# A change to a kernel

A Trainium2 kernel in raw Bass. Each change is traced through the code before it is run; then its result is given, and at the end why.

## The inputs

The reference program's inputs, by name, type and shape:

~~~text
x: float32 [3125, 64]
src: int32 [103125]
dst: int32 [103125]
edge_attr_64: float32 [103125, 64]
edge_weight: float32 [103125]
L1_gnn_W: float32 [64, 64]
L1_gnn_b: float32 [64]
L2_gnn_u: float32 [1, 64]
L2_gnn_W1: float32 [128, 128]
L2_gnn_b1: float32 [128]
L2_gnn_W2: float32 [128, 64]
L2_gnn_b2: float32 [64]
L3_gnn_u: float32 [1, 16]
L3_gnn_W1a: float32 [128, 64]
L3_gnn_b1a: float32 [64]
L3_gnn_W1b: float32 [64, 64]
L3_gnn_b1b: float32 [64]
L3_gnn_W2a: float32 [128, 64]
L3_gnn_b2a: float32 [64]
L3_gnn_W2b: float32 [64, 64]
L3_gnn_b2b: float32 [64]
~~~

## The kernel

This version passes the check below. Parts that the changes do not touch are left out, as marked.

~~~python
from contextlib import ExitStack
import concourse.bass as bass
from concourse import mybir
from concourse.alu_op_type import AluOpType as ALU
F32 = mybir.dt.float32
BF16 = mybir.dt.bfloat16
F16 = mybir.dt.float16
I32 = mybir.dt.int32
U16 = mybir.dt.uint16
ACT = mybir.ActivationFunctionType
AX = mybir.AxisListType
N_NODES, N_EDGES, D = 3125, 103125, 64
NT = 25
NP = N_NODES // NT
EP = 125
ET = N_EDGES // EP
CENTRE = (N_NODES - 1) // 2
EPS = 1e-5
MAGIC = 12582912.0
EA_W = (3 * D + 2) // 2
M_DST, M_KEY, M_W = 0, 1, 2
META = 4
STEP = 8192
ROW = EA_W + META + D
PAD_ROWS = 256
N_ROWS = N_EDGES + PAD_ROWS
WIN = 256
# ... lines 28 to 33 stand in the diff
KW = 640
UNROLL = 5
CHUNK, SUB = 11, 3
HB = 3
def layer_norm_relu(nc, dve, link, sqrt_in, sqrt_out, n_before, tiles, x, h, centred, stat, std):
    x, h, centred, stat, std = x[:, tiles, :], h[:, tiles, 0:D], centred[:, tiles, :], stat[:, tiles], std[:, tiles]
    per_node = lambda t: t.unsqueeze(2).to_broadcast([NP, tiles.stop - tiles.start, D])
    link(nc.vector.tensor_reduce(stat, x, AX.X, ALU.add))
    link(nc.vector.tensor_scalar(stat, stat, 1.0 / D, None, ALU.mult))
    link(nc.vector.tensor_tensor(centred, x, per_node(stat), ALU.subtract))
    link(nc.vector.tensor_tensor(h, centred, centred, ALU.mult))
    link(nc.vector.tensor_reduce(stat, h, AX.X, ALU.add))
    nc.vector.tensor_scalar(stat, stat, 1.0 / D, EPS, ALU.mult, ALU.add).then_inc(sqrt_in, 1)
    dve.wait_ge(sqrt_out, n_before + 1)
    link(nc.vector.reciprocal(std, std))
    link(nc.vector.scalar_tensor_tensor(h, centred, 0.0, per_node(std), ALU.max, ALU.mult))
# ... lines 50 to 57 left out
def linker(engine, sem):
    count = [0]
    def link(ins):
        count[0] += 1
        ins.then_inc(sem, 1)
        engine.wait_ge(sem, count[0])
    return link
def build(nc, x_in, src_in, dst_in, ea_in, ew_in, gW, gb, W1, b1, W2, b2, W1a, b1a, W1b, b1b, W2a, b2a, W2b, b2b,
          c_ident, c_iota, c_key, c_step, c_base, c_adv, c_tri, c_hmask, c_hfold, out):
    ctx = ExitStack()
    with ctx:
        def sb(name, shape, dt=F32):
            return ctx.enter_context(nc.sbuf_tensor(name, shape, dt))
        def dram(name, shape, dt):
            return nc.dram_tensor(name, shape, dt, kind="Internal").ap()
# ... lines 73 to 75 left out
        iota4 = sb("iota4", [128, NP, 4], F16)
        tile_steps = sb("tile_steps", [128, NT])
        tile_bases = sb("tile_bases", [128, NT])
        keys = sb("keys_of_windows", [128, NT, 2, NW, 2], BF16)
# ... lines 80 to 96 left out
        filled = [ctx.enter_context(nc.semaphore(f"filled{i}")) for i in range(NG)]
# ... lines 98 to 112 left out
def prep(nc, g):
    tri, ident, x, h = g["tri"], g["ident"], g["x"], g["h"]
    with ExitStack() as ctx:
        def sb(name, shape, dt=F32):
            return ctx.enter_context(nc.sbuf_tensor(name, shape, dt))
        def ps(name, shape, dt=F32):
            return ctx.enter_context(nc.psum_tensor(name, shape, dt))
        def sem(name):
            return ctx.enter_context(nc.semaphore(name))
# ... lines 122 to 132 left out
        keys, keys16 = sb("keys", [EP, KW]), sb("keys16", [EP, NT], F16)
# ... lines 134 to 157 left out
        ints_in, next_in, ew_in, adv_in, w_in, pad_out, starts_out = (sem(n) for n in (
            "ints_in", "next_in", "ew_in", "adv_in", "w_in", "pad_out", "starts_out"))
        ea_in = [sem(f"ea_in{j}") for j in range(SUB)]
        moved = [sem(f"moved{j}") for j in range(SUB)]
        next_pad, w_zero, exp_done, flag_in, flag_sum, counted, tot_ready, off_ready, off_used, ranked = (sem(n) for n in (
            "next_pad", "w_zero", "exp_done", "flag_in", "flag_sum", "counted", "tot_ready", "off_ready", "off_used", "ranked"))
        tposed, tcopied, q_done, hi_done, row_done, chain, pad_ready, hist_onehots, hist_added, hist_done = (sem(n) for n in (
            "turned", "turned_copied", "q_done", "hi_done", "row_done", "row_chain", "pad_ready", "hist_onehots", "hist_added",
            "hist_done"))
        h75_ready, folded, row_ready, base_ready, rmax_ready, rmax_t, rounds_ready, starts_ready, stored_once, table_chain = (
            sem(n) for n in ("h75_ready", "folded", "row_ready", "base_ready", "rmax_ready", "rmax_t", "rounds_ready",
                             "starts_ready", "stored_once", "table_chain"))
        dch, sqrt_in, sqrt_out = sem("dve_chain_order"), sem("sqrt_in0"), sem("sqrt_out0")
        ea_v = g["ea_in"].rearrange("(i t) d -> i t d", t=ET)
        wa2 = g["wa_bot2"]
        def parts(j, a):
            return rowbuf[j][:].bitcast(BF16)[:, :, a * D:(a + 1) * D]
        with nc.Block() as block:
            @block.sync
            def _(sp):
# ... lines 178 to 182 left out
                sp.dma_start(nxt_i[EP - 1:EP, 0:ET - 1], g["dst_in"][1 + body:N_EDGES].unsqueeze(0)).then_inc(next_in, 16)
                sp.dma_start(ew[:], g["ew_in"].rearrange("(i t) -> i t", t=ET)).then_inc(ew_in, 16)
                for to, of in ((ident[:], g["c_ident"]), (tri[:], g["c_tri"]), (hmask[:], g["c_hmask"]),
                               (hfold[:], g["c_hfold"]), (keys[:], g["c_key"].to_broadcast([EP, KW])),
                               (g["iota4"][:], g["c_iota"].rearrange("o (j s) -> o j s", s=4).to_broadcast([128, NP, 4])),
                               (g["tile_bases"][:], g["c_base"].to_broadcast([128, NT])),
                               (g["tile_steps"][:], g["c_step"].to_broadcast([128, NT])),
                               (x[:], g["x_in"].rearrange("(k i) d -> i k d", i=NP)),
                               (g["b1a_bc"][:], g["b1a"].unsqueeze(0).to_broadcast([EP, D]))):
# ... lines 192 to 196 left out
                on_all = lambda b: b.unsqueeze(0).to_broadcast([NP, D])
                for to, of in ((w["gW"][:], g["gW"]), (w["W1"][:], g["W1"]), (w["W2"][:], g["W2"]),
                               (w["W1a"][:], g["W1a"][0:D, :]), (w["W1b"][0:D, 1, :], g["W1b"]),
                               (w["W1b"][D:D + 1, 1, :], g["b1b"].unsqueeze(0)), (w["W2a"][:], g["W2a"]), (w["W2b"][:], g["W2b"]),
                               (w["b1"][:], g["b1"].unsqueeze(1)), (w["b2a"][:], g["b2a"].unsqueeze(1)),
# ... lines 202 to 205 left out
                with sp.Fori(0, steps_n) as it:
                    for j in range(SUB):
                        sp.wait_ge(row_done, it * SUB + 1)
                        sp.dma_start(ea[j][:], ea_v[:, bass.ds(it * SUB * CHUNK + j * CHUNK, CHUNK), :]).then_inc(ea_in[j], 16)
                sp.wait_ge(pad_ready, 1)
                sp.dma_start(g["rows"][N_EDGES:N_ROWS, :].rearrange("(i j) w -> i j w", j=2), pad[:]).then_inc(pad_out, 16)
                sp.sem_inc(stored_once, 1)
                sp.wait_ge(rounds_ready, 1)
                rounds = sp.value_load(g["rounds_i"][0:1, 0:1], min_val=1, max_val=MAX_ROUNDS)
                with sp.Fori(0, rounds) as r:
                    sp.wait_ge(starts_ready, r + 1)
                    sp.dma_start(g["tab"][bass.ds(r * NT, NT), :], starts_i[:]).then_inc(starts_out, 16)
                    sp.wait_ge(starts_out, r * 16 + 16)
                    sp.sem_inc(stored_once, 1)
# ... lines 220 to 222 left out
            def _(act):
                act.wait_ge(ew_in, 16)
                nc.scalar.activation(ew[:], ew[:], ACT.Exp, scale=-1.0).then_inc(exp_done, 1)
                act.sem_inc(tcopied, 1)
                def step(it, again):
                    for j in range(SUB):
# ... lines 229 to 232 left out
                        nc.scalar.activation(parts(j, 0), ea[j][:], ACT.Copy).then_inc(hi_done, 1)
                        act.wait_ge(tposed, n + 1)
                        act.wait_ge(q_done, n + 1)
                        nc.scalar.activation(ea_t[:, 0:pairs_n - 1, 0:EP], ps_t[:, 0:pairs_n - 1, 0:EP], ACT.Copy)
                        nc.scalar.activation(ea_t[0:D, pairs_n - 1, 0:EP], ps_t[0:D, pairs_n - 1, 0:EP], ACT.Copy).then_inc(tcopied, 1)
                step(0, False)
                with act.Fori(1, steps_n) as it:
# ... lines 240 to 242 left out
            def _(dve):
# ... lines 244 to 257 left out
                dve.sem_inc(row_done, 1)
                dve.sem_inc(counted, 1)
                dve.sem_inc(ranked, 1)
                dve.wait_ge(ints_in, 32)
                def tile_of(tile_f, node_i, centre_to=None):
# ... lines 263 to 265 left out
                    link(nc.vector.tensor_scalar(tile_f, tmp[:], -float(NP // 2), 1.0 / NP, ALU.add, ALU.mult))
# ... lines 267 to 276 left out
                nc.vector.scalar_tensor_tensor(meta[:, :, M_KEY], p_f[:], float(STEP), src_c[:], ALU.mult, ALU.add)
                nc.vector.tensor_copy(p16[:], p_f[:])
                dve.wait_ge(g["consts_in"], 16 * 10)
                nc.vector.tensor_copy(keys16[:], keys[:, 0:NT])
# ... lines 281 to 283 left out
                nc.vector.tensor_scalar(nkeys_f[:], flag[:], float((NT - 1) * fives), float(fives), ALU.mult, ALU.add)
                link(nc.vector.tensor_scalar(mul[:], flag[:], float(NT - 1), 1.0, ALU.mult, ALU.add))
                link(nc.vector.tensor_copy(nkeys_i[:], nkeys_f[0:1, :]))
                link(nc.vector.tensor_scalar(tmp[:], p_f[:], flag[:], None, ALU.mult))
                link(nc.vector.tensor_scalar(scan[:, 0], q_f[:], mul[:], None, ALU.mult))
                link(nc.vector.tensor_tensor(key16[:], tmp[:], scan[:, 0], ALU.add))
                key_steps = dve.value_load(nkeys_i[0:1, 0:1], min_val=fives, max_val=fives * NT)
                with dve.Fori(0, key_steps) as k:
                    for j in range(UNROLL):
                        if j:
                            dve.wait_ge(counted, k * UNROLL + j)
                        nc.vector.tensor_scalar(mask[:, j % 2], key16[:], keys[:, bass.ds(k * UNROLL + j, 1)], 0.0, ALU.is_equal,
                                                ALU.add, accum_out=tot[:, bass.ds(k * UNROLL + j, 1)]).then_inc(counted, 1)
                    dve.wait_ge(counted, k * UNROLL + UNROLL + 1)
                dve.sem_inc(tot_ready, 1)
                dve.wait_ge(exp_done, 1)
                w_parts = meta[:].bitcast(BF16)[:, :, 2 * M_W:2 * M_W + 4]
                nc.vector.memset(w_parts[:, :, 3:4], 0.0)
                link(nc.vector.tensor_copy(w_parts[:, :, 0:1], ew[:].unsqueeze(2)))
                link(nc.vector.tensor_tensor(tmp[:].unsqueeze(2), ew[:].unsqueeze(2), w_parts[:, :, 0:1], ALU.subtract))
                link(nc.vector.tensor_copy(w_parts[:, :, 1:2], tmp[:].unsqueeze(2)))
                link(nc.vector.tensor_tensor(w_parts[:, :, 2:3], tmp[:].unsqueeze(2), w_parts[:, :, 1:2], ALU.subtract))
# ... lines 306 to 308 left out
                link(nc.vector.tensor_tensor_scan(incl[:], ones_w[:, 0:KW], col[:], 0.0, ALU.mult, ALU.add))
# ... lines 310 to 314 left out
                dve.sem_inc(off_used, 1)
                def key_mask(k, j):
                    nc.vector.tensor_scalar(mask[:, j % 2], key16[:], keys[:, bass.ds(k * UNROLL + j, 1)], None,
                                            ALU.is_equal).then_inc(ranked, 1)
                def key_count(k, j):
                    nc.vector.tensor_tensor_scan(scan[:, j % 2], ones_w[:], mask[:, j % 2], off[:, bass.ds(k * UNROLL + j, 1)],
                                                 ALU.mult, ALU.add).then_inc(ranked, 1)
# ... lines 322 to 324 left out
                with dve.Fori(0, key_steps) as k:
# ... lines 326 to 341 left out
                with dve.Fori(0, steps_n) as it:
                    for j in range(SUB):
# ... lines 344 to 346 left out
                        nc.vector.tensor_tensor(rest[:], ea[j][:], parts(j, 0), ALU.subtract).then_inc(chain, 1)
                        nc.vector.tensor_copy(rowbuf[j][:].bitcast(F32)[:, :, EA_W:EA_W + META],
                                              meta[:, bass.ds(tile0, CHUNK), :])
                        dve.wait_ge(chain, n * 3 + 1)
                        nc.vector.tensor_copy(parts(j, 1), rest[:]).then_inc(chain, 1)
                        nc.vector.tensor_copy(posbuf[j][:], pos_i[:, bass.ds(tile0, CHUNK)])
                        dve.wait_ge(chain, n * 3 + 2)
                        nc.vector.tensor_tensor(parts(j, 2), rest[:], parts(j, 1), ALU.subtract).then_inc(chain, 1)
                        dve.wait_ge(chain, n * 3 + 3)
                        dve.wait_ge(q_done, n + 2)
                        nc.vector.tensor_tensor(
                            rowbuf[j][:].bitcast(F32)[:, :, EA_W + META:ROW],
                            ps_q[:].rearrange("p a (b d) -> p (a b) d", d=D)[:, 0:CHUNK, :],
                            g["b1a_bc"][:].unsqueeze(1).to_broadcast([EP, CHUNK, D]), ALU.add).then_inc(row_done, 1)
                    dve.wait_ge(hist_added, it + 1)
                    for out, of in ((oh_q, q16), (oh_p, p16)):
                        last = nc.vector.tensor_tensor(out[:], of[:, bass.ds(it * cols, cols)].unsqueeze(1).to_broadcast([EP, NT, cols]),
                                                       keys16[:].unsqueeze(2).to_broadcast([EP, NT, cols]), ALU.is_equal)
                    last.then_inc(hist_onehots, 1)
                dve.wait_ge(hist_done, 1)
                nc.vector.tensor_tensor(h75[:], ps_hist[:], hmask[:], ALU.mult).then_inc(h75_ready, 1)
# ... lines 368 to 373 left out
                link(nc.vector.tensor_tensor_scan(start[:], ones_w[0:NT, 0:NT], cnt[:], base[:], ALU.mult, ALU.add))
                link(nc.vector.tensor_tensor(start[:], start[:], cnt[:], ALU.subtract))
                link(nc.vector.tensor_tensor(half[:], start[:], ident[0:NT, 0:NT], ALU.mult))
# ... lines 377 to 381 left out
                link(nc.vector.tensor_scalar(half[:], ident[0:NT, 0:NT], -0.5, 1.0, ALU.mult, ALU.add))
                link(nc.vector.tensor_tensor(half[:], half[:], cnt[:], ALU.mult))
# ... lines 384 to 387 left out
                link(nc.vector.tensor_scalar(r_max[:], r_max[:], WIN / 2 - 0.25, 1.0 / WIN, ALU.add, ALU.mult))
# ... lines 389 to 391 left out
                dve.sem_inc(rounds_ready, 1)
                rounds = dve.value_load(g["rounds_i"][0:1, 0:1], min_val=1, max_val=MAX_ROUNDS)
                dve.wait_ge(adv_in, 16)
                with dve.Fori(0, rounds) as r:
# ... lines 396 to 406 left out
            def _(pe):
# ... lines 408 to 415 left out
                pe.sem_inc(q_done, 1)
                pe.sem_inc(hist_added, 1)
                pe.wait_ge(w_in, 32)
                nc.tensor.matmul(ps_hist[:], zeros[:], zeros[:], start=True, stop=False)
                with pe.Fori(0, steps_n) as it:
# ... lines 421 to 448 left out
            def _(pool):
                with pool.Fori(0, steps_n) as it:
                    for j in range(SUB):
                        pool.wait_ge(row_done, it * SUB + j + 2)
                        alone(pool, g)
                        for t in range(CHUNK):
                            nc.gpsimd.indirect_dma_start(
                                g["rows"], bass.IndirectOffsetOnAxis(ap=posbuf[j][:, t:t + 1], axis=0),
# ... lines 457 to 460 left out
def alone(engine, g):
    engine.sem_inc(g["passed"], 1)
def clear(nc, sems):
    for s in sems:
        nc.sync.sem_clear(s)
    nc.all_engine_barrier()
def load_windows(sp, g, name, rnd, window, filled, freed, w0, w1):
    sp.sem_inc(freed, NG)
    with ExitStack() as ctx:
        starts = [ctx.enter_context(sp.register(f"{name}_start{i}")) for i in range(NG)]
        with sp.Fori(0, NT) as q:
            for half in range(2):
                sp.reg_load(starts, g["tab"][bass.ds(rnd * NT + q, 1), half * HALF:half * HALF + NG])
                for i in range(NG):
                    w = half * NG + i
                    at_row = sp.snap(starts[i], min_val=0, max_val=N_EDGES)
                    if w % 2 == 0:
                        sp.wait_ge(freed, q * NG + w // 2 + 1)
                    sp.dma_start(window[:, w, :, :],
                                 g["rows"][bass.ds(at_row, WIN), w0:w1].rearrange("(i j) e -> i j e", j=2)
                                 ).then_inc(filled[w // 2], 16)
def lagged(engine, now, later):
    def outer(q, first):
        for n in range(NG):
            now(q, n)
            for lag, step in later:
                if n >= lag:
                    step(q, n - lag)
                elif not first:
                    step(q - 1, NG + n - lag)
    outer(0, True)
    with engine.Fori(1, NT) as q:
        outer(q, False)
    for n in range(NG, NG + max(lag for lag, _ in later)):
        for lag, step in later:
            if n - lag < NG:
                step(NT - 1, n - lag)
def ring(n):
    return 2 if n == NG - 1 else n % 2
def at(tile, i, n=NP):
    return tile[:, bass.ds(i, 1), 0:n].rearrange("p o c -> p (o c)")
def outer_keys(g, q, kind, w0, w1):
    return g["keys"][:, bass.ds(q, 1), kind, w0:w1, :].rearrange("p o w j -> p (o w) j")
def work_out_keys(nc, g, q, target, source, w0, w1):
    static = min(w1, NT)
    n = static - w0
    base, steps = g["tile_bases"], g["tile_steps"]
    nc.vector.scalar_tensor_tensor(outer_keys(g, q, OF_SRC, w0, static), source[:, 0:n, :], base[:, bass.ds(q, 1)],
                                   steps[:, w0:static].unsqueeze(2).to_broadcast([128, n, 2]), ALU.subtract, ALU.subtract)
    last = nc.vector.tensor_tensor(outer_keys(g, q, OF_DST, w0, static), target[:, 0:n, :],
                                   base[:, w0:static].unsqueeze(2).to_broadcast([128, n, 2]), ALU.subtract)
    if w1 == NW:
        nc.vector.tensor_scalar(outer_keys(g, q, OF_SRC, NT, NW), source[:, n:n + 1, :], base[:, bass.ds(q, 1)],
                                steps[:, bass.ds(q, 1)], ALU.subtract, ALU.subtract)
# ... lines 515 to 528 stand in the diff
        filled = g["filled"]
        freed = ctx.enter_context(nc.semaphore(f"freed_k_{nc.next_id()}"))
        name = f"again{nc.next_id()}"
        with nc.Block() as block:
            @block.sync
            def _(sp):
                load_windows(sp, g, name, rnd, numbers, filled, freed, EA_W, EA_W + 2)
            @block.vector
            def _(dve):
                with dve.Fori(0, NT) as q:
                    for i in range(NG):
                        dve.wait_ge(filled[i], q * 32 + 32)
                    of = numbers[:].bitcast(F32)
                    work_out_keys(nc, g, q, of[:, :, :, M_DST], of[:, :, :, M_KEY], 0, NW).then_inc(freed, NG)
        clear(nc, filled + [freed])
def pass_by_src(nc, g, rnd_count):
    h, agg_t, agg_e, cnt = g["h"], g["agg_t"], g["agg_e"], g["cnt_src"]
    with ExitStack() as ctx:
        def sb(name, shape, dt=F32):
            return ctx.enter_context(nc.sbuf_tensor(name, shape, dt))
# ... lines 549 to 557 stand in the diff
        staged_t, staged_e = sb("staged_t0", [D, NP]), sb("staged_e0", [NP, 3 * D + 1])
        h_diag = sb("h_diag", [NP, D])
        ps_mat = [ctx.enter_context(nc.psum_tensor(f"ps_mat{i}", [NP, 2, NP], F32)) for i in range(3)]
# ... lines 561 to 568 stand in the diff
                @block.sync
                def _(sp):
                    load_windows(sp, g, "src", rnd, window, filled, freed, 0, ROW)
# ... lines 572 to 617 stand in the diff
                        k = q * NG + n
                        pe.wait_ge(copied, k + 3)
                        if n == 0:
                            pe.wait_ge(staged, q + 1)
                        if n == NG - 1:
                            pe.wait_ge(diag_in, q + 1)
                        for w in range(2):
                            first, final = n == 0 and w == 0, n == NG - 1 and w == 1
# ... lines 626 to 632 stand in the diff
                    lagged(pe, build_matrix, [(1, use_matrix)])
# ... lines 634 to 644 stand in the diff
                        k = q * NG + n
                        act.wait_ge(built, k + 1)
                        act.wait_ge(freed, k + NG - 1)
                        nc.scalar.activation(mat[:, ring(n)], ps_mat[ring(n)][:], ACT.Copy).then_inc(copied, 1)
                    def stage(q, n):
                        if n == NG - 1:
                            act.wait_ge(freed, NG + (q + 1) * NG)
                            act.wait_ge(added, q + 1)
                            nc.scalar.activation(staged_t[:], ps_t[:, 0:NP], ACT.Copy)
                            nc.scalar.activation(staged_e[:], ps_e[:, 0:3 * D + 1], ACT.Copy).then_inc(staged, 1)
                    lagged(act, weigh_low, [(1, copy_matrix), (2, stage)])
                @block.gpsimd
                def _(pool):
                    pool.sem_inc(added, 1)
                    pool.sem_inc(staged, 1)
                    with pool.Fori(0, NT) as q:
                        pool.wait_ge(staged, q + 1)
                        alone(pool, g)
                        nc.gpsimd.tensor_copy(h_diag[:], at(h, q, D)).then_inc(diag_in, 1)
                        pool.wait_ge(staged, q + 2)
                        alone(pool, g)
                        nc.gpsimd.tensor_tensor(at(agg_t, q), at(agg_t, q), staged_t[:], ALU.add)
                        for a in range(3):
                            nc.gpsimd.tensor_tensor(at(agg_e, q, D), at(agg_e, q, D), staged_e[:, a * D:(a + 1) * D],
                                                    ALU.add).then_inc(pchain, 1)
                            pool.wait_ge(pchain, q * 3 + a + 1)
# ... lines 671 to 677 stand in the diff
        def sb(name, shape, dt=F32):
# ... lines 679 to 692 stand in the diff
            with nc.Else():
                nc.all_engine_barrier()
            with nc.Block() as block:
# ... lines 696 to 711 stand in the diff
                        k = d * NG + n
                        pe.wait_ge(hots, k + 1)
# ... lines 714 to 721 stand in the diff
                        if n == 0:
                            pe.wait_ge(staged, d)
                        for w in range(2):
                            inner = 2 * n + w if 2 * n + w < NT else d
                            last = nc.tensor.matmul(ps_e[:, 0:3 * D + 1], mat[:, ring(n), w, :], at(hs, inner, 3 * D + 1),
                                                    start=n == 0 and w == 0, stop=n == NG - 1 and w == 1)
                        last.then_inc(freed, 1)
                    lagged(pe, build_matrix, [(1, use_matrix)])
                @block.scalar
                def _(act):
                    act.sem_inc(copied, 2)
                    def copy_matrix(d, n):
                        k = d * NG + n
                        act.wait_ge(built, k + 1)
                        act.wait_ge(freed, k + NG - 1)
                        nc.scalar.activation(mat[:, ring(n)], ps_mat[ring(n)][:], ACT.Copy).then_inc(copied, 1)
                    def stage(d, n):
                        if n == NG - 1:
                            act.wait_ge(freed, NG + (d + 1) * NG)
                            act.wait_ge(added, d + 1)
                            nc.scalar.activation(staged_e[:], ps_e[:, 0:3 * D + 1], ACT.Copy).then_inc(staged, 1)
                    lagged(act, copy_matrix, [(1, stage)])
                @block.gpsimd
                def _(pool):
                    pool.sem_inc(added, 1)
                    with pool.Fori(0, NT) as d:
                        pool.wait_ge(staged, d + 1)
                        alone(pool, g)
                        for a in range(3):
                            nc.gpsimd.tensor_tensor(at(agg, d, D), at(agg, d, D), staged_e[:, a * D:(a + 1) * D],
                                                    ALU.add).then_inc(pchain, 1)
                            pool.wait_ge(pchain, d * 3 + a + 1)
# ... lines 754 to 760 stand in the diff
        def sb(name, shape, dt=F32):
            return ctx.enter_context(nc.sbuf_tensor(name, shape, dt))
        def sem(name):
            return ctx.enter_context(nc.semaphore(name))
        window = sb("window3", [128, NW, 2, ROW], I32)
        iota_f = sb("iota_f", [128, NP])
        by_src = sb("by_src3", [128, NG, 4, NP])
        by_dst = sb("by_dst3", [128, NG, NP, 4], BF16)
        turned = sb("turned3", [NP, 3, 4, 128], BF16)
        pre, msg = sb("pre3", [128, 3, 4, D]), sb("msg3", [128, 3, 4, D])
        staged_t = sb("staged_t3", [D, NP])
        ident_b = sb("ident_b", [128, 128], BF16)
        ps_turn = [ctx.enter_context(nc.psum_tensor(f"ps_turn{i}", [NP, 4, 128], BF16)) for i in range(3)]
        ps_p = [ctx.enter_context(nc.psum_tensor(f"ps_p{i}", [128, 4, D], F32)) for i in range(3)]
        ps_t = ctx.enter_context(nc.psum_tensor("ps_msg_t", [D, 512], F32))
        filled = g["filled"]
        freed, hots, turned_s, copied, gathered, pre_done, msg_done, staged, added = (sem(n) for n in (
            "freed3", "onehots3", "turned_sem3", "copied3", "gathered3", "pre_done3", "msg_done3", "staged3", "added3"))
        with nc.Block() as block:
            @block.vector
            def _(dve):
                nc.vector.tensor_copy(ident_b[:], g["ident"][:])
                nc.vector.tensor_copy(iota_f[:], g["iota4"][:, :, 0])
        with nc.Fori(0, rnd_count) as rnd:
            with nc.If(rnd_count > 1):
                keys_again(nc, g, rnd)
            with nc.Else():
                nc.all_engine_barrier()
            with nc.Block() as block:
                @block.sync
                def _(sp):
# ... lines 792 to 798 stand in the diff
                        nc.vector.tensor_tensor(by_src[:, n], iota_f[:].unsqueeze(1).to_broadcast([128, 4, NP]),
                                                of_src.unsqueeze(2).to_broadcast([128, 4, NP]), ALU.is_equal).then_inc(hots, 1)
                    def add_q(q, n):
                        k = q * NG + n
                        dve.wait_ge(filled[n], q * 32 + 32)
                        dve.wait_ge(gathered, k + 3)
                        dve.wait_ge(msg_done, k + 1)
                        nc.vector.tensor_tensor(pre[:, ring(n)], ps_p[ring(n)][:],
# ... lines 807 to 813 stand in the diff
                    pe.sem_inc(gathered, 2)
                    def turn(q, n):
                        k = q * NG + n
                        pe.wait_ge(hots, k + 1)
                        pe.wait_ge(copied, k + 1)
                        for s in range(4):
                            last = nc.tensor.transpose(ps_turn[ring(n)][:, s, :], by_dst[:, n, :, s], ident_b[:])
                        last.then_inc(turned_s, 1)
                    def gather(q, n):
                        k = q * NG + n
                        pe.wait_ge(copied, k + 3)
                        pe.wait_ge(pre_done, k + 1)
                        for w in range(2):
                            part = at(hs, 2 * n + w if 2 * n + w < NT else q, 3 * D)
                            for j in range(2):
                                for a in range(3):
                                    last = nc.tensor.matmul(ps_p[ring(n)][:, 2 * w + j, :], turned[:, ring(n), 2 * w + j, :],
                                                            part[:, a * D:(a + 1) * D], start=a == 0, stop=a == 2)
                        last.then_inc(gathered, 1)
                    def scatter(q, n):
                        k = q * NG + n
                        pe.wait_ge(msg_done, k + 3)
                        if n == 0:
                            pe.wait_ge(staged, q)
                        for s in range(4):
                            last = nc.tensor.matmul(ps_t[:, 0:NP], msg[:, ring(n), s, :], by_src[:, n, s, :],
                                                    start=n == 0 and s == 0, stop=n == NG - 1 and s == 3)
                        last.then_inc(freed, 1)
                    lagged(pe, turn, [(1, gather), (3, scatter)])
                @block.scalar
                def _(act):
                    act.sem_inc(copied, 2)
                    act.sem_inc(msg_done, 2)
                    def copy_turned(q, n):
# ... lines 848 to 850 left out
                        nc.scalar.activation(turned[:, ring(n)], ps_turn[ring(n)][:], ACT.Copy).then_inc(copied, 1)
                    def relu(q, n):
                        k = q * NG + n
                        act.wait_ge(pre_done, k + 3)
                        act.wait_ge(freed, k + NG - 1)
                        nc.scalar.activation(msg[:, ring(n)], pre[:, ring(n)], ACT.Relu).then_inc(msg_done, 1)
                    def stage(q, n):
                        if n == NG - 1:
                            act.wait_ge(freed, NG + (q + 1) * NG)
                            act.wait_ge(added, q + 1)
                            nc.scalar.activation(staged_t[:], ps_t[:, 0:NP], ACT.Copy).then_inc(staged, 1)
                    lagged(act, copy_turned, [(2, relu), (3, stage)])
                @block.gpsimd
                def _(pool):
                    pool.sem_inc(added, 1)
                    with pool.Fori(0, NT) as q:
                        pool.wait_ge(staged, q + 1)
                        alone(pool, g)
                        nc.gpsimd.tensor_tensor(at(agg_t, q), at(agg_t, q), staged_t[:], ALU.add).then_inc(added, 1)
            clear(nc, filled + [freed, hots, turned_s, copied, gathered, pre_done, msg_done, staged, added])
# ... lines 871 to 874 left out
def on_nodes(row, tiles):
    return row[:].unsqueeze(1).to_broadcast([NP, tiles.stop - tiles.start, D])
def bank_tiles():
    return [(b, slice(tiles[0], tiles[-1] + 1)) for b, tiles in groups(BANK)]
def banks(nc, ctx, name, n, shape, dt=F32):
    return [ctx.enter_context(nc.psum_tensor(f"{name}{i}", shape, dt)) for i in range(n)]
def turn_group(nc, g, bank, src, width, tiles):
    for j, k in enumerate(tiles):
        last = nc.tensor.transpose(bank[0:width, j * NP:(j + 1) * NP], src[:, k, 0:width], g["ident"][0:NP, 0:NP])
# ... lines 884 to 887 left out
        last = nc.tensor.matmul(bank[:, 0:n], weights, features[:, c0:c0 + n], start=t == 0, stop=t == len(terms) - 1)
    return last
def empty_group(nc, dst, bank, tiles, func, **more):
    c0, n = tiles[0] * NP, len(tiles) * NP
    m = dst.shape[0]
    return nc.scalar.activation(dst[:, c0:c0 + n], bank[0:m, 0:n], func, **more)
def by_node(nc, outs, features, weights, tiles, sem):
    for k in tiles:
        ins = nc.tensor.matmul(outs[k // BANK][:, k % BANK, :], features[:, k * NP:(k + 1) * NP], weights, start=True, stop=True)
        if k % BANK == BANK - 1 or k == NT - 1:
            ins.then_inc(sem, 1)
def after_l0(nc, g):
    x, h, hs, agg_t, centred = g["x"], g["h"], g["hs"], g["agg_t"], g["centred"]
    with ExitStack() as ctx:
        ps_out = banks(nc, ctx, "l0_out", 4, [NP, BANK, D])
        sums_out, chain, sqrt_in, sqrt_out = (ctx.enter_context(nc.semaphore(n)) for n in (
# ... lines 904 to 925 left out
def after_l1(nc, g):
# ... lines 927 to 930 left out
    with ExitStack() as ctx:
        def sb(name, shape, dt=F32):
            return ctx.enter_context(nc.sbuf_tensor(name, shape, dt))
# ... lines 934 to 942 left out
        with nc.Block() as block:
# ... lines 944 to 948 left out
            def _(dve):
# ... lines 950 to 952 left out
                for _, tiles in groups(BANK):
                    t = slice(tiles[0], tiles[-1] + 1)
                    nc.vector.tensor_tensor(agg[:, t, :], agg[:, t, :], inv[:, t].unsqueeze(2).to_broadcast([NP, len(tiles), D]),
                                            ALU.mult).then_inc(means, 1)
                for b, t in bank_tiles():
# ... lines 958 to 962 left out
                    dve.sem_inc(normed2, 1)
                for b, t in bank_tiles():
# ... lines 965 to 969 left out
                    dve.sem_inc(normed3, 1)
# ... lines 971 to 1009 left out
            def _(act):
                for i, tiles in fours:
                    act.wait_ge(turned, i + 1)
                    empty_group(nc, feat, ps_turn[i % 2], tiles, ACT.Copy).then_inc(emptied, 1)
# ... lines 1014 to 1016 left out
                for i in range(n4 + 1):
                    if i % 2 == 1 and (i + 1) // 2 < n_banks:
                        root((i + 1) // 2)
                    if i < n4:
                        act.wait_ge(turned, n4 + i + 1)
                        empty_group(nc, cat_t, ps_turn[(n4 + i) % 2], fours[i][1], ACT.Copy).then_inc(emptied, 1)
# ... lines 1023 to 1027 left out
                for i, tiles in fours:
# ... lines 1029 to 1031 left out
                    empty_group(nc, h_t, ps_turn[(2 * n4 + i) % 2], tiles, ACT.Copy).then_inc(emptied, 1)
def finish(nc, g):
    x, w, agg_t, cnt, centred, ident, cat_t = g["x"], g["w"], g["agg_t"], g["cnt_src"], g["centred"], g["ident"], g["cat3_t"]
    with ExitStack() as ctx:
        def sb(name, shape, dt=F32):
            return ctx.enter_context(nc.sbuf_tensor(name, shape, dt))
# ... lines 1038 to 1042 left out
        sums_out, means, turned, emptied, agg_done, agg_used, hid_done, hid_used, made, chain, ready, stored = (
            ctx.enter_context(nc.semaphore(n)) for n in (
# ... lines 1045 to 1048 left out
        with nc.Block() as block:
            @block.vector
            def _(dve):
# ... lines 1052 to 1054 left out
                link(nc.vector.tensor_tensor(mean[:, :, D:D + 1], cnt[:].unsqueeze(2), inv[:].unsqueeze(2), ALU.mult))
                for b, tiles in groups(BANK):
                    t = slice(tiles[0], tiles[-1] + 1)
                    dve.wait_ge(sums_out, b + 1)
                    nc.vector.tensor_tensor(mean[:, t, 0:D], ps_out[b][:, 0:len(tiles), :],
                                            inv[:, t].unsqueeze(2).to_broadcast([NP, len(tiles), D]), ALU.mult).then_inc(means, 1)
                for b, tiles in groups(BANK):
                    t = slice(tiles[0], tiles[-1] + 1)
                    dve.wait_ge(made, b + 1)
# ... lines 1064 to 1066 left out
            def _(pe):
# ... lines 1068 to 1071 left out
                for i in range(n4 + 3):
# ... lines 1073 to 1087 left out
                    if i >= 3:
                        pe.wait_ge(hid_used, i - 2)
                        by_node(nc, ps_out, hidden, w["W2b"][:], fours[i - 3][1], made)
            @block.scalar
            def _(act):
                for i in range(n4 + 2):
                    if i < n4:
                        act.wait_ge(turned, i + 1)
                        empty_group(nc, mean_t, ps_turn[i % 2], fours[i][1], ACT.Copy).then_inc(emptied, 1)
                    if 1 <= i <= n4:
                        act.wait_ge(agg_done, i)
                        empty_group(nc, cat_t[D:2 * D, :], ps_agg[D:2 * D, :], fours[i - 1][1], ACT.Copy).then_inc(agg_used, 1)
# ... lines 1100 to 1112 left out
def constants():
# ... lines 1114 to 1116 left out
    for w in range(NW):
# ... lines 1118 to 1131 left out
def kernel(**inputs):
# ... lines 1133 to 1140 left out
    for name, a in given.items():
        a = _np.ascontiguousarray(a)
        arrays[f"in_{name}_dram"] = a
        args.append(nc.dram_tensor(f"in_{name}_dram", a.shape, _mybir.dt.from_np(a.dtype), kind="ExternalInput").ap())
    args.append(nc.dram_tensor("out_0_dram", (N_NODES, D), F32, kind="ExternalOutput").ap())
# ... lines 1146 to 1148 left out
~~~

## The check

Each version is built for the chip and then run in the instruction-level simulator with its race detector on. The run must end, and the outputs must be finite and agree with the reference within bounds. A version can fail by a data race, a semaphore race, a deadlock, NaN or inf, wrong values, a read of memory that it has not written, or a refusal by the build. The simulator fills memory that was never written with NaN and refuses most reads of bytes that still belong to an earlier tile.

## Change 1, to the kernel above

~~~diff
--- before.py
+++ after.py
@@ -28,6 +28,8 @@
 NW = NT + 1
 NG = NW // 2
 CUTS = (0, 7, NG)
+LOW_ON_VECTOR = (2, 6, 10)
+LOWS = NG - len(LOW_ON_VECTOR)
 HALF = 16
 MAX_ROUNDS = -(-N_EDGES // WIN)
 OF_SRC, OF_DST = 0, 1
@@ -515,14 +517,15 @@
         last = nc.vector.tensor_scalar(outer_keys(g, q, OF_DST, NT, NW), target[:, n:n + 1, :], base[:, bass.ds(q, 1)],
                                        None, ALU.subtract)
     return last
+def lows(n):
+    return sum(i not in LOW_ON_VECTOR for i in range(n))
 def one_hots(nc, g, out, keys4):
     return nc.vector.tensor_tensor(out, g["iota4"][:], keys4.rearrange("p w j -> p (w j)").unsqueeze(1)
                                    .to_broadcast([128, NP, 4]), ALU.is_equal)
-def one_hots_of(nc, g, out, s0, keys):
-    n = keys.shape[1] * keys.shape[2]
-    view = lambda t: t[:, :, s0:s0 + 2 * n].rearrange("p c (w j) -> p c w j", j=2)
-    return nc.vector.tensor_tensor(view(out), view(g["iota4"][:]), keys.rearrange("p q w j -> p (q w) j").unsqueeze(1)
-                                   .to_broadcast([128, NP, n, 2]), ALU.is_equal)
+def both_one_hots(nc, g, out, keys):
+    return nc.vector.tensor_tensor(
+        out, g["iota4"][:].unsqueeze(1).to_broadcast([128, 2, NP, 4]),
+        keys.rearrange("p k w j -> p k (w j)").unsqueeze(2).to_broadcast([128, 2, NP, 4]), ALU.is_equal)
 def keys_again(nc, g, rnd):
     with ExitStack() as ctx:
         numbers = ctx.enter_context(nc.sbuf_tensor(f"numbers_{nc.next_id()}", [128, NW, 2, 2], I32))
@@ -549,9 +552,8 @@
         def sem(name):
             return ctx.enter_context(nc.semaphore(name))
         window = sb("window0", [128, NW, 2, ROW], I32)
-        weight = sb("weight0", [128, 2, NW, 2], BF16)
-        by_src = sb("by_src0", [128, NG, NP, 4], BF16)
-        by_dst = sb("by_dst0", [128, 3, NP, 4], BF16)
+        weight = sb("weight0", [128, 3, NW, 2], BF16)
+        hot = sb("one_hots_0", [128, NG, 2, NP, 4], BF16)
         low_w = sb("low_weights0", [128, NW, 2])
         weighted = sb("weighted0", [128, NG, 3, NP, 4], BF16)
         mat = sb("mat0", [NP, 3, 2, NP])
@@ -561,8 +563,8 @@
         ps_t = ctx.enter_context(nc.psum_tensor("ps_agg_t", [D, 512], F32))
         ps_e = ctx.enter_context(nc.psum_tensor("ps_agg_e", [NP, 512], F32))
         filled = g["filled"]
-        freed, hots, built, copied, staged, added, pchain, diag_in, keyed, by_dst_done, low_done = (sem(n) for n in (
-            "freed0", "onehots0", "built0", "copied0", "staged0", "added0", "pool_chain0", "diag_in0", "keyed0", "by_dst_done0",
+        freed, hots, built, copied, staged, added, pchain, diag_in, keyed, made, low_done = (sem(n) for n in (
+            "freed0", "onehots0", "built0", "copied0", "staged0", "added0", "pool_chain0", "diag_in0", "keyed0", "made0",
             "low_done0"))
         with nc.Fori(0, rnd_count) as rnd:
             with nc.Block() as block:
@@ -572,46 +574,45 @@
                 @block.vector
                 def _(dve):
                     dve.sem_inc(hots, 2)
-                    with dve.Fori(0, NT) as q:
-                        for c in range(len(CUTS) - 1):
-                            g0, g1 = CUTS[c], CUTS[c + 1]
-                            w0, w1 = 2 * g0, 2 * g1
-                            for n in range(g0, g1):
-                                dve.wait_ge(filled[n], q * 32 + 32)
-                            dve.wait_ge(hots, q * NG + g0 + 2)
-                            dve.wait_ge(low_done, q * NG + g0 + 1)
+                    def make(q, n):
+                        k = q * NG + n
+                        if n in CUTS:
+                            w0, w1 = 2 * n, 2 * CUTS[CUTS.index(n) + 1]
+                            for i in range(w0 // 2, w1 // 2):
+                                dve.wait_ge(filled[i], q * 32 + 32)
+                            dve.wait_ge(hots, k + 1)
+                            dve.wait_ge(low_done, q * LOWS + lows(w1 // 2))
                             of = window[:, w0:w1].bitcast(F32)
                             work_out_keys(nc, g, q, of[:, :, :, EA_W + M_DST], of[:, :, :, EA_W + M_KEY], w0, w1)
                             w_parts = window[:, w0:w1].bitcast(BF16)[:, :, :, 2 * (EA_W + M_W):2 * (EA_W + M_W) + 3]
-                            nc.vector.tensor_copy(weight[:, :, w0:w1, :].rearrange("p a w j -> p w j a"), w_parts[:, :, :, 0:2])
+                            nc.vector.tensor_copy(weight[:, :, w0:w1, :].rearrange("p a w j -> p w j a"), w_parts)
                             nc.vector.tensor_copy(low_w[:, w0:w1, :].unsqueeze(3), w_parts[:, :, :, 2:3]).then_inc(keyed, 1)
-                            dve.wait_ge(keyed, q * (len(CUTS) - 1) + c + 1)
-                            for n in range(g0, g1):
-                                dve.wait_ge(freed, q * NG + n + 1)
-                                dve.wait_ge(hots, q * NG + n + 1)
-                                dve.wait_ge(low_done, q * NG + n + 1)
-                                one_hots(nc, g, by_dst[:, ring(n)], outer_keys(g, q, OF_DST, 2 * n, 2 * n + 2)).then_inc(by_dst_done, 1)
-                                one_hots(nc, g, by_src[:, n], outer_keys(g, q, OF_SRC, 2 * n, 2 * n + 2))
-                                dve.wait_ge(by_dst_done, q * NG + n + 1)
-                                for a in range(2):
-                                    last = nc.vector.tensor_tensor(
-                                        weighted[:, n, a], by_dst[:, ring(n)],
-                                        weight[:, a, 2 * n:2 * n + 2, :].rearrange("p w j -> p (w j)").unsqueeze(1)
-                                        .to_broadcast([128, NP, 4]), ALU.mult)
-                                last.then_inc(hots, 1)
+                            dve.wait_ge(keyed, q * (len(CUTS) - 1) + CUTS.index(n) + 1)
+                        dve.wait_ge(freed, k + 1)
+                        both_one_hots(nc, g, hot[:, n], g["keys"][:, bass.ds(q, 1), :, 2 * n:2 * n + 2, :]
+                                      .rearrange("p o k w j -> p (o k) w j")).then_inc(made, 1)
+                    def weigh(q, n):
+                        dve.wait_ge(made, q * NG + n + 1)
+                        parts = 3 if n in LOW_ON_VECTOR else 2
+                        nc.vector.tensor_tensor(
+                            weighted[:, n, 0:parts], hot[:, n, OF_DST].unsqueeze(1).to_broadcast([128, parts, NP, 4]),
+                            weight[:, 0:parts, 2 * n:2 * n + 2, :].rearrange("p a w j -> p a (w j)").unsqueeze(2)
+                            .to_broadcast([128, parts, NP, 4]), ALU.mult).then_inc(hots, 1)
+                    lagged(dve, make, [(1, weigh)])
                 @block.tensor
                 def _(pe):
                     def build_matrix(q, n):
                         k = q * NG + n
                         pe.wait_ge(hots, k + 3)
-                        pe.wait_ge(low_done, k + 3)
+                        if n not in LOW_ON_VECTOR:
+                            pe.wait_ge(low_done, (q + 1) * LOWS + lows(n) + 1)
                         pe.wait_ge(copied, k + 1)
                         for w in range(2):
                             for j in range(2):
                                 for a in range(3):
                                     s = 2 * w + j
                                     last = nc.tensor.matmul(ps_mat[ring(n)][:, w, :], weighted[:, n, a, :, s],
-                                                            by_src[:, n, :, s], start=(j == 0 and a == 0),
+                                                            hot[:, n, OF_SRC, :, s], start=(j == 0 and a == 0),
                                                             stop=(j == 1 and a == 2))
                         last.then_inc(built, 1)
                     def use_matrix(q, n):
@@ -626,7 +627,7 @@
                             nc.tensor.matmul(ps_t[:, 0:NP], h_diag[:] if final else h[:, 2 * n + w, :], mat[:, ring(n), w, :],
                                              start=first, stop=final)
                             for j in range(2):
-                                last = nc.tensor.matmul(ps_e[:, 0:3 * D + 1], by_src[:, n, :, 2 * w + j],
+                                last = nc.tensor.matmul(ps_e[:, 0:3 * D + 1], hot[:, n, OF_SRC, :, 2 * w + j],
                                                         window[:, 2 * n + w, j, 0:EA_W].bitcast(BF16)[:, 0:3 * D + 1],
                                                         start=first and j == 0, stop=final and j == 1)
                         last.then_inc(freed, 1)
@@ -634,11 +635,13 @@
                 @block.scalar
                 def _(act):
                     act.sem_inc(copied, 2)
-                    act.sem_inc(low_done, 2)
+                    act.sem_inc(low_done, LOWS)
                     def weigh_low(q, n):
-                        act.wait_ge(by_dst_done, q * NG + n + 1)
+                        if n in LOW_ON_VECTOR:
+                            return
+                        act.wait_ge(made, q * NG + n + 1)
                         for t in range(4):
-                            last = nc.scalar.activation(weighted[:, n, 2, :, t], by_dst[:, ring(n), :, t], ACT.Copy,
+                            last = nc.scalar.activation(weighted[:, n, 2, :, t], hot[:, n, OF_DST, :, t], ACT.Copy,
                                                         scale=low_w[:, 2 * n + t // 2, t % 2:t % 2 + 1])
                         last.then_inc(low_done, 1)
                     def copy_matrix(q, n):
@@ -671,7 +674,7 @@
                             alone(pool, g)
                         nc.gpsimd.tensor_tensor(cnt[:, bass.ds(q, 1)], cnt[:, bass.ds(q, 1)],
                                                 staged_e[:, 3 * D:3 * D + 1], ALU.add).then_inc(added, 1)
-            clear(nc, filled + [freed, hots, built, copied, staged, added, pchain, diag_in, keyed, by_dst_done, low_done])
+            clear(nc, filled + [freed, hots, built, copied, staged, added, pchain, diag_in, keyed, made, low_done])
 def pass_by_dst(nc, g, rnd_count):
     agg, cnt, hs, keys = g["agg_1"], g["cnt_dst"], g["hs"], g["keys"]
     with ExitStack() as ctx:
@@ -679,14 +682,14 @@
             return ctx.enter_context(nc.sbuf_tensor(name, shape, dt))
         def sem(name):
             return ctx.enter_context(nc.semaphore(name))
-        by_src = sb("by_src1", [128, NG, NP, 4], BF16)
-        by_dst = sb("by_dst1", [128, NG, NP, 4], BF16)
+        by_target = sb("keys_by_target", [128, NT, 2, NW, 2], BF16)
+        hot = sb("one_hots_1", [128, NG, 2, NP, 4], BF16)
         mat = sb("mat1", [NP, 3, 2, NP], BF16)
         staged_e = sb("staged_e1", [NP, 3 * D + 1])
         ps_mat = [ctx.enter_context(nc.psum_tensor(f"ps_cnt_mat{i}", [NP, 2, NP], F32)) for i in range(3)]
         ps_e = ctx.enter_context(nc.psum_tensor("ps_agg_1", [NP, 512], F32))
-        freed, hots, built, copied, staged, added, pchain = (sem(n) for n in (
-            "freed1", "onehots1", "built1", "copied1", "staged1", "added1", "pool_chain1"))
+        freed, hots, built, copied, staged, added, pchain, keyed = (sem(n) for n in (
+            "freed1", "onehots1", "built1", "copied1", "staged1", "added1", "pool_chain1", "keyed1"))
         with nc.Fori(0, rnd_count) as rnd:
             with nc.If(rnd_count > 1):
                 keys_again(nc, g, rnd)
@@ -696,16 +699,16 @@
                 @block.vector
                 def _(dve):
                     dve.sem_inc(freed, NG)
+                    for kind in (OF_SRC, OF_DST):
+                        nc.vector.tensor_copy(by_target[:, :, kind, 0:NT, :],
+                                              keys[:, :, kind, 0:NT, :].rearrange("p q d j -> p d q j"))
+                    nc.vector.tensor_copy(by_target[:, :, :, NT, :], keys[:, :, :, NT, :]).then_inc(keyed, 1)
+                    dve.wait_ge(keyed, 1)
                     with dve.Fori(0, NT) as d:
                         for n in range(NG):
                             dve.wait_ge(freed, d * NG + n + 1)
-                            for kind, out in ((OF_DST, by_dst), (OF_SRC, by_src)):
-                                if n < NG - 1:
-                                    last = one_hots_of(nc, g, out[:, n], 0, keys[:, 2 * n:2 * n + 2, kind, bass.ds(d, 1), :])
-                                else:
-                                    one_hots_of(nc, g, out[:, n], 0, keys[:, NT - 1:NT, kind, bass.ds(d, 1), :])
-                                    last = one_hots_of(nc, g, out[:, n], 2, keys[:, bass.ds(d, 1), kind, NT:NW, :])
-                            last.then_inc(hots, 1)
+                            both_one_hots(nc, g, hot[:, n], by_target[:, bass.ds(d, 1), :, 2 * n:2 * n + 2, :]
+                                          .rearrange("p o k w j -> p (o k) w j")).then_inc(hots, 1)
                 @block.tensor
                 def _(pe):
                     def build_matrix(d, n):
@@ -714,8 +717,8 @@
                         pe.wait_ge(copied, k + 1)
                         for w in range(2):
                             for j in range(2):
-                                last = nc.tensor.matmul(ps_mat[ring(n)][:, w, :], by_src[:, n, :, 2 * w + j],
-                                                        by_dst[:, n, :, 2 * w + j], start=j == 0, stop=j == 1)
+                                last = nc.tensor.matmul(ps_mat[ring(n)][:, w, :], hot[:, n, OF_SRC, :, 2 * w + j],
+                                                        hot[:, n, OF_DST, :, 2 * w + j], start=j == 0, stop=j == 1)
                         last.then_inc(built, 1)
                     def use_matrix(d, n):
                         pe.wait_ge(copied, d * NG + n + 3)
@@ -754,7 +757,7 @@
                             alone(pool, g)
                         nc.gpsimd.tensor_tensor(cnt[:, bass.ds(d, 1)], cnt[:, bass.ds(d, 1)],
                                                 staged_e[:, 3 * D:3 * D + 1], ALU.add).then_inc(added, 1)
-            clear(nc, [freed, hots, built, copied, staged, added, pchain])
+            clear(nc, [freed, hots, built, copied, staged, added, pchain, keyed])
 def pass_messages(nc, g, rnd_count):
     agg_t, hs = g["agg_t"], g["hs"]
     with ExitStack() as ctx:
@@ -792,7 +795,7 @@
                     load_windows(sp, g, "msg", rnd, window, filled, freed, 0, ROW)
                 @block.vector
                 def _(dve):
-                    def both_one_hots(q, n):
+                    def make(q, n):
                         dve.wait_ge(freed, q * NG + n + 1)
                         one_hots(nc, g, by_dst[:, n], outer_keys(g, q, OF_DST, 2 * n, 2 * n + 2))
                         of_src = outer_keys(g, q, OF_SRC, 2 * n, 2 * n + 2).rearrange("p w j -> p (w j)")
@@ -807,7 +810,7 @@
                                                 window[:, 2 * n:2 * n + 2, :, EA_W + META:ROW].bitcast(F32)
                                                 .rearrange("p w j d -> p (w j) d"),
                                                 ALU.add).then_inc(pre_done, 1)
-                    lagged(dve, both_one_hots, [(2, add_q)])
+                    lagged(dve, make, [(2, add_q)])
                 @block.tensor
                 def _(pe):
                     pe.sem_inc(pre_done, 2)
~~~

### Trace

1. Hunks in order.
 - Constants: `LOW_ON_VECTOR = (2, 6, 10)`, `LOWS = 10`; NT=25, NW=26, NG=13, CUTS=(0,7,13).
 - Helpers: `lows(n)` added, `one_hots_of` removed, `both_one_hots` added.
 - pass_by_src buffers: `weight` gets 3 planes; `hot` [128,13,2,125,4] BF16 replaces `by_src` and the 3-slot `by_dst`; `made` replaces `by_dst_done`.
 - pass_by_src vector: `make`/`weigh` through `lagged`.
 - pass_by_src tensor and scalar: new `low_done` counts, reads of `hot`, ACT skips n in 2, 6, 10; `clear` list renamed.
 - pass_by_dst: `by_target` table, `hot`, semaphore `keyed`; `clear` list extended.
 - pass_messages: a local function renamed to `make`.

2. Are the new operands legal?
 - `both_one_hots`: out `hot[:, n]` is [128,2,125,4]. iota4 has a zero step over the 2. The keys view has steps 52, 0, 1 over (2,125,4). That is three free dimensions on each operand; the removed `one_hots_of` also ran with three, on a keys view stepping 0, 104, 1.
 - `weigh`: out is [128,parts,125,4], `hot` steps 0 over parts, `weight` steps 52, 0, 1. Again three, within the 3-D patterns the Trainium skill gives for a two-tensor VectorE instruction.
 - The weight copy is [128,w,2,3] on both sides, and BF16 columns 198:201 hold the three parts.
 - All start at partition 0, so the Trainium skill's hang with inputs in different quadrants does not arise.

3. Space. `hot` is 13*2*500*2 = 26000 B per partition against 13000+3000 before; `weight` grows from 208 to 312 B. pass_by_src rises by 10104 B: 34320 (window) + 312 + 26000 + 208 + 39000 + 3000 + 500 + 772 + 256 = 104368 B. pass_by_dst adds 5200 B. The resident buffers are partly in lines left out, so the total cannot be formed. The limit is about 208 KiB, leaving roughly 108 KB for residents; the visible kinds (x, h, keys 5200, agg_t 12800 and so on) are a few KB to 12.8 KB each. Some risk remains.

4. Does the chunk wait on `hots` deadlock or pass early? `dve.wait_ge(hots, k + 1)`, start value 2. `lagged` runs make(k) and then weigh(k-1), so before make(k) weighs 0..k-2 are issued: 2 + (k-1) = k+1. At k=0 the value is 2, need 1. At k=13, 12 weighs give 14, need 14. At k=20, 19 give 21, need 21. The wait is attainable and demands every issued weigh. At (q,0) the unissued weigh (q-1,12) reads weight windows 24:26, while the copy rewrites 0:14. At (q,7) the pending weigh(q,6) reads 12:14, while 14:26 is rewritten. Disjoint.

5. Is `low_w` overwritten while ACT reads it? `low_done` starts at 10. Chunk 0 waits for 10q+lows(7) = 10q+5; after ACT has done (q-1, n<7) the count is 10+10(q-1)+5 = 10q+5. Chunk 1 waits for 10q+10, all of q-1. For q=0 these are 5 and 10, both met by `act.sem_inc(low_done, LOWS)`. The counts match the buffers exactly.

6. Does PE wait for the right low product? n=0, q=0: `(q + 1) * LOWS + lows(n) + 1` = 11, the first ACT increment. n=3: lows(3)=2, so 13, the third (n=0,1,3). n=12, q=24: 250+9+1 = 260 = 10 + 250, the last. For n=2, 6, 10 no wait is needed, because `parts = 3` makes DVE write plane 2 before its `hots` increment, and `hots >= k+3` means weigh(k) finished. In the other cases DVE writes planes 0:2 and ACT plane 2, disjoint bytes.

7. Can `make` overwrite a `hot[:, n]` still in use? `dve.wait_ge(freed, k + 1)` with 13 added by SP means uses 0..k-13 are done, that is use(q-1,n). On PE that follows build(q-1,n), which had waited for weigh(q-1,n) through `hots` and for ACT through `low_done`. All four kinds of reader (DVE, ACT, build, use) are covered, as is the old `weighted[:, n]`. The three-slot ring for `by_dst` is gone, so its DVE wait per n on `low_done` has nothing left to protect.

8. Same-engine order on DVE: keys, weight and low_w are written, and `keyed` rises on the last copy. VectorE is strict FIFO in the Trainium skill, but its queue order does not make a read after a write safe. Here `dve.wait_ge(keyed, 2q + index + 1)` stands before the reads. `weigh` reads `hot` only after `made >= k+1`, the increment of its own one-hot. ACT waits for the same value. Both read-after-writes are fenced.

9. Window refills: SP refills pair n at `freed >= q*13+n+1`, after use(q-1,n). DVE's reads of that window end before `keyed`, hence before weigh, build and use. Ordered.

10. Is there a cycle now that make(q,0) holds back weigh(q-1,12)? make(q,0) needs pairs 0..6 of q, hence use(q-1,6), which PE runs after build(q-1,7); weighs up to (q-1,11) are issued. make(q,7) needs pair 12, hence use(q-1,12), after build(q,0), whose weigh(q,0) is issued after make(q,1). ACT's weigh_low(q,0) precedes copy(q-1,12) and needs only make(q,0). At the end `lagged` issues weigh(24,12). No cycle is seen.

11. Is `by_target` the same data? The first two copies give by_target[d,kind,q,j] = keys[q,kind,d,j] for q<25; steps on the read side are 2, 104, 1. The third gives slot 25 = keys[d,kind,25,j]. For n=12, slots 24:26 reproduce keys[24,kind,d] and keys[d,kind,25], the removed pair. All 5200 B are written before `dve.wait_ge(keyed, 1)`. `keyed` is in the `clear` list, so a second round starts at 0 with a barrier between. `hot` kinds 0 and 1 are src and dst, which the PE reads match. `freed` guards reuse, since use(k) follows build(k).

12. Values: plane 2 of `weight` is the same BF16 low part that `low_w` widens, times 0 or 1, so moving it to DVE changes no result. No printed call of `one_hots_of` remains; `one_hots` stays defined for pass_messages.

13. Weighing: every count matches. The riskiest new access is `make` rewriting `hot[:, n, OF_DST]`, which ACT and DVE read a pass earlier; `pe.wait_ge(low_done, (q + 1) * LOWS + lows(n) + 1)` followed by `dve.wait_ge(freed, k + 1)` closes it. The residual doubt is the 10104 B against an unseen total. A pass is expected.

Verdict before the run: it passes the check (chance of passing: 87 in 100).

### Result

The version passed the check.

## Why change 1 passed

A near version failed with a semaphore race:

~~~text
SemaphoreRace: Activation (I-2224) increments semaphore 172:low_done0 from 9 to 10 and is not ordered after PE (I-1591)'s wait for it >= 9, which can be met by Activation (I-2220) (incremented it to 9) and also by this update: on hardware the wait may pass after either.
~~~

From that version to this one:

~~~diff
--- before.py
+++ after.py
@@ -30,5 +30,5 @@
 CUTS = (0, 7, NG)
 LOW_ON_VECTOR = (2, 6, 10)
-LOW_CREDIT = 7
+LOWS = NG - len(LOW_ON_VECTOR)
 HALF = 16
 MAX_ROUNDS = -(-N_EDGES // WIN)
@@ -518,4 +518,6 @@
                                        None, ALU.subtract)
     return last
+def lows(n):
+    return sum(i not in LOW_ON_VECTOR for i in range(n))
 def one_hots(nc, g, out, keys4):
     return nc.vector.tensor_tensor(out, g["iota4"][:], keys4.rearrange("p w j -> p (w j)").unsqueeze(1)
@@ -580,5 +582,5 @@
                                 dve.wait_ge(filled[i], q * 32 + 32)
                             dve.wait_ge(hots, k + 1)
-                            dve.wait_ge(low_done, k + 1)
+                            dve.wait_ge(low_done, q * LOWS + lows(w1 // 2))
                             of = window[:, w0:w1].bitcast(F32)
                             work_out_keys(nc, g, q, of[:, :, :, EA_W + M_DST], of[:, :, :, EA_W + M_KEY], w0, w1)
@@ -603,5 +605,6 @@
                         k = q * NG + n
                         pe.wait_ge(hots, k + 3)
-                        pe.wait_ge(low_done, k + LOW_CREDIT + 1)
+                        if n not in LOW_ON_VECTOR:
+                            pe.wait_ge(low_done, (q + 1) * LOWS + lows(n) + 1)
                         pe.wait_ge(copied, k + 1)
                         for w in range(2):
@@ -633,8 +636,7 @@
                 def _(act):
                     act.sem_inc(copied, 2)
-                    act.sem_inc(low_done, LOW_CREDIT)
+                    act.sem_inc(low_done, LOWS)
                     def weigh_low(q, n):
                         if n in LOW_ON_VECTOR:
-                            act.sem_inc(low_done, 1)
                             return
                         act.wait_ge(made, q * NG + n + 1)
~~~

The weakest place is PE's wait for the low products that ACT makes. In the near version `weigh_low` skipped n = 2, 6 and 10 with `act.sem_inc(low_done, 1)`, and PE waited for `k + LOW_CREDIT + 1`. For q = 0, n = 1 that is 1 + 7 + 1 = 9: credit 7, then 8 from n = 0 and 9 from n = 1, likely I-2220. The bump for n = 2, likely I-2224, makes 10.

The rule is on the Trainium skill's PSUM page: a sequencer instruction waits only until earlier instructions are dispatched, not completed. Nothing between the two on ACT repairs this: `copy_matrix(0, 0)` waits for `built >= 1`, which is `build_matrix(0, 0)`. So the bump may land before n = 1's product, and PE's 9 is met without it. The message says just that.

Here the skipped n returns without any increment. Apart from the initial `act.sem_inc(low_done, LOWS)`, only `last.then_inc(low_done, 1)` raises the semaphore, on completion, in ACT's strict FIFO order. PE waits under `if n not in LOW_ON_VECTOR:` for `(q + 1) * LOWS + lows(n) + 1`, which is 12 for q = 0, n = 1: 10 + 2. The next increment, for n = 3, follows `copy_matrix(0, 1)`, which waits for `built >= 2` and so for PE's wait.

On a chip. No chip run of this version is shown, and a pass in the simulator leaves that open.

The trace in hindsight. The forecast was right. Step 6 decided it: its values 11, 13 and 260 recount correctly, and it shows why n = 2, 6 and 10 need no wait. It counts increments without asking whether each fires on completion or from the sequencer, which is what the near version got wrong; step 13 names `hot[:, n, OF_DST]` as riskiest instead. Step 3 rested on resident buffers in left-out lines, with the size of `agg_t` inferred; the pass settles that the space suffices. It also settles, for the simulator, the absence of a cycle in step 10 and the operand forms of step 2.

To carry over. When a change lets an engine skip some work items that a semaphore counts, check that the count is not filled by a sequencer `sem_inc` standing behind unfinished engine work, unless it is ordered after every wait that does not count it. Recount the waits over the items that still increment on completion.
